# A change to a kernel

A Trainium2 kernel in raw Bass. Each change is traced through the code before it is run; then its result is given, and at the end why.

## The inputs

The reference program's inputs, by name, type and shape:

~~~text
x: float32 [2, 1024, 256]
cond_1024: float32 [2, 256]
L0_cond_Wx: float32 [256, 1024]
L0_cond_Wh: float32 [256, 1024]
L0_cond_b: float32 [1024]
L1_cond_W_router: float32 [8, 512]
L1_cond_router_bias: float32 [8]
L1_cond_s_w1: float32 [2, 512, 256]
L1_cond_s_w3: float32 [2, 512, 256]
L1_cond_s_w2: float32 [2, 256, 512]
L1_cond_r_w1: float32 [8, 256, 256]
L1_cond_r_w2: float32 [8, 256, 256]
~~~

## The kernel

This version passes the check below. Parts that the changes do not touch are left out, as marked.

~~~python
from contextlib import ExitStack
import numpy as np
import concourse.bass as bass
from concourse import mybir
ALU = mybir.AluOpType
ACT = mybir.ActivationFunctionType
F32 = mybir.dt.float32
F16 = mybir.dt.float16
U32 = mybir.dt.uint32
AX = mybir.AxisListType
P = 128
B, T, D = 2, 1024, 256
KC = D // P
H4 = 4 * D
MC = H4 // P
HC = KC * B
GATES = MC * B
G, F, O, I = range(4)
PARTS = 2
LOW_COPIES, HIGH_COPIES = 12, 7
APART = 16
EARLY = 2
BESIDE = 384
LO = 2.0 ** 12
NTOK = B * T
BANK = 512
TS = 64
TT = TS * B
NT = T // TS
HS = 8
PIECES = TS // HS
NE = 8
FSH = 1024
NQ = FSH // P
HR = 256
RC = HR // P
F_OF, G_OF, C_OF = 1, 2, 3
I_OF, O_OF = 1, 2
TF_OF, TO_OF, TC_OF = 1, 2, 3
LOGITS = 1
LT = 3
UP1 = {3 * q + 2: q for q in range(NQ)}
UP3 = {3 * q + 3: q for q in range(NQ)}
SILU = {3 * q + 3: q for q in range(NQ)}
TIMES = {3 * q + 4: q for q in range(NQ)}
DOWN_SH = {3 * q + 7 if q < NQ - 1 else 3 * q + 8: q for q in range(NQ)}
SPREAD = {26: (0, 1), 34: (2, 3), 43: (4, 5), 47: (6,), 49: (7,)}
ROUTED = (27, 30, 35, 39, 44, 48, 52, 56)
UP_R0 = {s: e for e, s in enumerate(ROUTED)}
UP_R1 = {s + 1: e for e, s in enumerate(ROUTED)}
GATE = {s + 2: e for e, s in enumerate(ROUTED)}
DOWN_R0 = {s + 2: e for e, s in enumerate(ROUTED[1:] + (ROUTED[-1] + 2,))}
DOWN_R1 = {s + 1: e for s, e in DOWN_R0.items()}
LAST = max(DOWN_R1)
MF = MC // 2
XW_FIRST = [(1, m) for m in range(MC)] + [(n, m) for n in range(2, NT) for m in range(MF)]
TERMS = ((0, 0), (0, 1), (1, 0))
PIECES_XW = [(m, c, j) for m in range(MF, MC) for c in range(KC) for j in range(len(TERMS))]
PER = KC * len(TERMS)
XW = {0: PIECES_XW[:PER], 4: PIECES_XW[PER:2 * PER]}
XW.update({5 + i: [p] for i, p in enumerate(PIECES_XW[2 * PER:])})
XW_END = {s: p[-1][0] for s, p in XW.items() if p[-1][1:] == (KC - 1, len(TERMS) - 1)}
XMAX_N = 256
NX, NW = KC * NTOK // XMAX_N, KC * H4 // XMAX_N
MAX_OF = NX + NW
TOP_ROW = MAX_OF + 2
SCALES = MAX_OF + 9
HI = {SCALES + 7 + i: i for i in range(NW)}
LO_OF = {SCALES + 8 + i: i for i in range(2 * NW)}
SPLIT_HI, SPLIT_LO = (60, 21), ((61, 63), (23, 26))
STAGE_AT = 6
WARM_UP, ROW_AT, ALL_AT = 56, 3, 5
ROUTER, ROUTER_AT = 26, 4
BETWEEN = (5, 8, 11, 14)
EDGE = {0: 2, 1: 1, TS - 1: 3}
LATE_BANKS, LAG, WARM = 5, 2, 8
def router_at(s):
    return s - ROUTER_AT + sum(b < s for b in BETWEEN)
def cond_resid_kernel(nc, xT, condT, wx, wh, bT, wr, rb, sw1, sw3, sw2, rw1, rw2, eye, iota, outT):
    with ExitStack() as ctx:
        def sb(name, shape, dt=F32):
            return ctx.enter_context(nc.sbuf_tensor(name, shape, dt))
        def sem(name):
            return ctx.enter_context(nc.semaphore(name))
        def bank(name, n=1):
            return ctx.enter_context(nc.psum_tensor(name, [P, n * BANK], F32))
        gates = bank("gates", 4)
        up_sh, up_rt, acc_lg, xw_next = (bank(n) for n in ("up_sh", "up_rt", "acc_lg", "xw_next"))
        def beside(q, n, at=BESIDE):
            return gates[:, q * BANK + at:q * BANK + at + n]
        parts = [beside(q, HC * PARTS, 0) for q in range(4)]
        i_sum, o_sum = (parts[q].rearrange("p (c j) -> p c j", j=PARTS)[:, :, PARTS - 1] for q in (I, O))
        gf_seed = gates.rearrange("p (q n) -> p q n", n=BANK)[:, 0:O, 0:HC * PARTS]
        g_sum, f_sum = (beside(q, HC * PARTS) for q in (G, F))
        tf = beside(F, HC, BESIDE + 32)
        fac, cs = (beside(I, HC * 3, BESIDE + 32 * j).rearrange("p (c j) -> p c j", j=3) for j in (0, 1))
        tc = beside(I, HC, BESIDE + 64)
        xw_first = [xw_next[:, 0:TT], up_rt[:, 0:TT]]
        a1, a3 = up_sh[:, 0:TT], up_rt[:, 0:TT]
        acc = acc_lg[:, 0:KC * TT]
        logits = acc_lg[:, KC * TT:KC * TT + NE]
        gb_ps = [up_sh[:, j * TT:(j + 1) * TT] for j in range(4)]
        late_up = [(up_sh, up_rt, xw_next, gates[:, 0:BANK], gates[:, BANK:2 * BANK])[j % LATE_BANKS][:, 0:2 * TT] for j in range(NE + NQ)]
        late_gb = [gates[:, 2 * BANK + e * TT:2 * BANK + (e + 1) * TT] for e in range(NE)]
        x_sb = sb("x_sb", [P, KC, NTOK + 2 * TT])
        xw = sb("xw", [P, (T + TS) * GATES])
        cond_sb = sb("cond_sb", [P, HC])
# ... lines 108 to 112 left out
        wx_part = [sb("wx_hi", [P, KC, H4], F16), sb("wx_lo", [P, KC, H4], F16)]
        x_part = [sb("x_hi", [P, KC, TT], F16), sb("x_lo", [P, KC, TT], F16)]
        b_sb = sb("b_sb", [P, MC])
        b_twice = sb("b_twice", [P, KC])
# ... lines 117 to 135 left out
        largest = sb("largest", [P, MAX_OF])
        first_banks = (up_sh, up_rt, xw_next, gates[:, O * BANK:(O + 1) * BANK])
        wh_times_lo = xw[:, TS * GATES:TS * GATES + KC * H4].rearrange("p (k n) -> p k n", k=KC)
        hw0 = sb("hw0", [P, GATES])
# ... lines 140 to 146 left out
        to = sb("to", [P, HC])
# ... lines 148 to 150 left out
        h_part = sb("h_part", [P, 2, KC, HS * B])
        x_new = sb("x_new", [P, KC, TT])
        xt = sb("xt", [P, KC, TT])
        rt = sb("rt", [P, 10, NE])
# ... lines 155 to 163 left out
        hid_rt = sb("hid_rt", [P, 2, RC, TT])
        osb = sb("osb", [P, KC, TT])
        def late(j, n=1):
            return xw[:, j * TT:(j + n) * TT]
        late_th, late_uu, late_hs = ([late(3 * q + j) for q in range(NQ)] for j in range(3))
        late_ge, late_hr = ([late(3 * NQ + 4 * e + 2 * j, 2).rearrange("p (c t) -> p c t", c=RC) for e in range(NE)] for j in range(2))
        s_lw, s_xw0, s_x = sem("wh_loaded"), sem("wx_loaded"), sem("x_loaded")
        s_in, s_mw = sem("router_loaded"), sem("moe_weights_loaded")
        s_scale, s_hi, s_lo = sem("scales_ready"), sem("weights_hi_ready"), sem("weights_lo_ready")
        s_xmax, s_wxs = sem("x_looked_over"), sem("wx_scale_ready")
        s_parts, s_xpart = sem("next_x_hi_ready"), sem("next_x_in_parts")
        s_link, s_own = sem("vector_setup_step"), sem("vector_step_done")
        s_setup = sem("vector_setup_done")
        s_lw0, s_eye, s_warm = sem("first_half_of_wh_loaded"), sem("eye_loaded"), sem("zeros_ready")
        s_row, s_one, s_top = sem("maxima_in_one_row"), sem("largest_of_all"), sem("largest_on_all_partitions")
        s_xwp0, s_xwc0 = sem("first_xw_product"), sem("first_xw_copied")
        s_hhi, s_hlo = sem("h_hi_ready"), sem("h_lo_ready")
        s_mul, s_mulio, s_sum, s_tanh = sem("f_g_multiplied"), sem("i_o_multiplied"), sem("f_g_c_summed"), sem("f_o_c_tanh")
        s_scan, s_seeded = sem("scan_operands_ready"), sem("i_seeds_in_place")
        s_piece, s_staged, s_added = sem("piece_of_steps_done"), sem("piece_staged"), sem("h_added_to_x")
        s_xt = sem("tile_copied")
        s_xwp, s_xwe = sem("xw_product"), sem("xw_copied")
        s_cond = sem("cond_spread")
        s_lg, s_lc, s_lt = sem("logits"), sem("logits_clamped"), sem("logits_tanh")
        s_chain = sem("vector_router_step")
        s_gate = sem("gates_ready")
        s_up, s_up3, s_act = sem("up_for_scalar"), sem("up_w3_done"), sem("activated")
        s_hs, s_hr = sem("shared_hidden_step"), sem("routed_hidden_ready")
        s_dn = sem("mixture_summed")
        s_gb = sem("late_gates_spread")
        s_fin, s_st, s_free = sem("tile_finished"), sem("tile_stored"), sem("output_buffer_free")
        def wx_slice(w, i, n):
            w = w[:].rearrange("p k g -> p (k g)")
            return w[:, i * KC * H4 // n:(i + 1) * KC * H4 // n]
        def take_back(eng, s, n):
            eng.wait_ge(s, n)
            eng.sem_inc(s, -n)
        block = ctx.enter_context(nc.Block())
        @block.sync
        def _(sp):
            sp.dma_start(wh_sb[:, 0, :], wh[:, 0, :]).then_inc(s_lw0, 16)
            for dst, src in ((wh_sb[:, 1, :], wh[:, 1, :]), (cond_sb[:], condT)):
                sp.dma_start(dst, src).then_inc(s_lw, 16)
            for dst, src in ((x_sb[:, :, 0:TT], xT[:, :, 0:TT]), (wx_sb[:], wx), (b_sb[:], bT)):
                sp.dma_start(dst, src).then_inc(s_xw0, 16)
            for dst, src in ((wr_sb[:], wr), (rb_sb[:], rb), (iota_sb[:], iota)):
                sp.dma_start(dst, src).then_inc(s_in, 16)
            sp.dma_start(x_sb[:, :, TT:NTOK], xT[:, :, TT:NTOK]).then_inc(s_x, 16)
            for dst, src in ((sw1_sb, sw1), (sw3_sb, sw3), (sw2_sb, sw2), (rw1_sb, rw1), (rw2_sb, rw2)):
                sp.dma_start(dst[:], src).then_inc(s_mw, 16)
            for n in range(NT - 1):
                sp.sem_inc(s_free, 1)
                take_back(sp, s_fin, KC)
                sp.dma_start(outT[:, :, n * TT:(n + 1) * TT], osb[:]).then_inc(s_st, 16)
                take_back(sp, s_st, 16)
            sp.sem_inc(s_free, 1)
            for c in range(KC):
                sp.wait_ge(s_fin, c + 1)
                sp.dma_start(outT[:, c, (NT - 1) * TT:NTOK], osb[:, c, :]).then_inc(s_st, 16)
            sp.wait_ge(s_st, 16 * KC)
        @block.gpsimd
        def _(pool):
            g = nc.gpsimd
            g.memset(x_sb[:, :, NTOK:NTOK + 2 * TT], 0.0).then_inc(s_added, 1)
            g.memset(xw[:, T * GATES:(T + TS) * GATES], 0.0).then_inc(s_added, 1)
            pool.wait_ge(s_added, 1)
            g.tensor_tensor(x_new[:, 0, 0:B], x_sb[:, 0, NTOK:NTOK + B], x_sb[:, 0, NTOK + B:NTOK + 2 * B], ALU.add).then_inc(s_added, 1)
            pool.wait_ge(s_xwc0, MC + 1)
            take_back(pool, s_added, 3)
            def stage(q, first):
                g.tensor_tensor(seeds[:, q % 2, :, :, 1].rearrange("p s g -> p (s g)"), xw[:, first],
                                unit.broadcast_to([P, HS * GATES]), ALU.mult).then_inc(s_staged, 1)
            def piece(q, tile):
                pool.wait_ge(s_piece, 2 * q + 1)
                first = tile * (TS * GATES) + ((q + 1) * HS + 1) * GATES
                stage(q + 1, slice(first, first + HS * GATES))
                pool.wait_ge(s_piece, 2 * q + 2)
                g.tensor_tensor(h_part[:, q % 2].rearrange("p k (s b) -> p k s b", b=B),
                                h32[:, q % 2, :, :].rearrange("p s (k b) -> p k s b", b=B),
                                half_lo.rearrange("p (k s b) -> p k s b", k=1, s=1).broadcast_to([P, KC, HS, B]),
                                ALU.mult).then_inc(s_added, 1)
                pool.wait_ge(s_added, 2 * q + 1)
                g.tensor_tensor(x_new[:, :, q * HS * B:(q + 1) * HS * B], h_part[:, q % 2],
                                x_sb[:, :, tile * TT + q * HS * B:tile * TT + (q + 1) * HS * B], ALU.add).then_inc(s_added, 1)
            def finish():
                pool.wait_ge(s_added, 2 * PIECES)
                g.tensor_copy(xt[:], x_new[:]).then_inc(s_xt, 1)
                take_back(pool, s_piece, 2 * PIECES)
                take_back(pool, s_added, 2 * PIECES)
            for q in range(PIECES):
                piece(q, 0)
            finish()
            for it in range(1, NT - 1):
                for q in range(PIECES):
                    piece(q, it)
                finish()
            for q in range(PIECES - 1):
                piece(q, NT - 1)
        @block.scalar
        def _(act):
            activation = nc.scalar.activation
            nc.scalar.dma_start(eye_sb[:], eye).then_inc(s_eye, 16)
            nc.scalar.preload_act_table(ACT.Gelu)
            act.wait_ge(s_scale, 4)
            for dst, src, by in ((wh_hi[:, :, 0:D], wh_sb[:, :, 0:D], wh_g), (wh_times_lo[:, :, 0:D], wh_sb[:, :, 0:D], wh_g_lo),
                                 (wh_hi[:, :, D:H4], wh_sb[:, :, D:H4], s_wh),
                                 (wh_times_lo[:, :, D:2 * D], wh_sb[:, :, D:2 * D], s_wh_lo),
                                 (wh_small[:], wh_hi[:, :, 2 * D:H4], 1.0 / LO)):
                if dst.dtype is F16 and src.dtype is F16:
                    act.wait_ge(s_hi, 4)
                activation(dst, src, ACT.Identity, scale=by).then_inc(s_hi, 1)
            act.wait_ge(s_scale, 5)
            by_unit = nc.scalar.alloc_register("by_unit")
            nc.scalar.reg_load(by_unit, to_tanh[0:1, :].bitcast(U32))
            def last_of(sums):
                return sums.rearrange("p (c j) -> p c j", j=PARTS)[:, :, PARTS - 1]
            def lstm(s):
                act.wait_ge(s_sum, 3 * s + F_OF)
                activation(tf, last_of(f_sum), ACT.Tanh, scale=by_unit).then_inc(s_tanh, 1)
                act.wait_ge(s_sum, 3 * s + G_OF)
                activation(addend[:, :, 0:2], last_of(g_sum).rearrange("p (c o) -> p c o", o=1).broadcast_to([P, HC, 2]),
                           ACT.Tanh, scale=by_unit).then_inc(s_scan, 1)
                act.wait_ge(s_mulio, 2 * s + I_OF)
                activation(fac[:, :, 1], i_sum, ACT.Tanh, scale=by_unit).then_inc(s_scan, 1)
                act.wait_ge(s_mulio, 2 * s + O_OF)
                activation(to[:], o_sum, ACT.Tanh, scale=by_unit).then_inc(s_tanh, 1)
                act.wait_ge(s_sum, 3 * s + C_OF)
                activation(tc, cs[:, :, 2], ACT.Tanh, scale=0.5).then_inc(s_tanh, 1)
            def first_tile(s):
                if s < len(XW_FIRST):
                    n, m = XW_FIRST[s]
                    if s == 0:
                        act.wait_ge(s_lo, 3)
                    act.wait_ge(s_xwp, s + 1)
                    activation(xw[:, n * TS * GATES:(n + 1) * TS * GATES].rearrange("p (t g) -> p t g", g=GATES)[:, :, m * B:(m + 1) * B],
                               xw_first[s % 2].rearrange("p (t b) -> p t b", b=B), ACT.Identity,
                               bias=b_twice[:, m:m + 1] if m < KC else b_sb[:, m:m + 1], scale=2.0 if m < KC else 1.0).then_inc(s_xwe, 1)
                if s in HI:
                    if HI[s] == 0:
                        act.wait_ge(s_wxs, 1)
                    activation(wx_slice(wx_part[0], HI[s], NW), wx_slice(wx_sb, HI[s], NW), ACT.Identity, scale=s_wx).then_inc(s_hi, 1)
            def mixture(s, xw_at=None):
                if s == LT:
                    act.wait_ge(s_lc, 1)
                    activation(rt[:, 1, :], rt[:, 0, :], ACT.Tanh, scale=-1.0 / 64).then_inc(s_lt, 1)
                if s in UP1:
                    act.wait_ge(s_up, UP1[s] + 1)
                    activation(th[:], a1, ACT.Tanh, scale=0.5).then_inc(s_act, 1)
                if s in XW_END and xw_at is not None:
                    m = XW_END[s]
                    act.wait_ge(s_xwp, m - MF + 1)
                    activation(xw_at[:, :, m * B:(m + 1) * B], xw_next[:, 0:TT].rearrange("p (t b) -> p t b", b=B), ACT.Identity,
                               bias=b_sb[:, m:m + 1], scale=xw_scale[:, 0:1]).then_inc(s_xwe, 1)
                if s in UP_R1:
                    act.wait_ge(s_up, NQ + UP_R1[s] + 1)
                    activation(ge[:], up_rt[:, 0:RC * TT].rearrange("p (c t) -> p c t", c=RC), ACT.Gelu).then_inc(s_act, 1)
            def split_hi(tile):
                activation(x_part[0][:], x_sb[:, :, (tile + 2) * TT:(tile + 3) * TT], ACT.Identity, scale=s_xin).then_inc(s_parts, 1)
            for s in range(TS):
                lstm(s)
                first_tile(s)
                if s == SPLIT_HI[0]:
                    split_hi(0)
            take_back(act, s_sum, 3 * TS)
            take_back(act, s_mulio, 2 * TS)
            take_back(act, s_xwp, len(XW_FIRST))
            for it in range(1, NT):
                xw_at = xw[:, (it + 1) * (TS * GATES):(it + 2) * (TS * GATES)].rearrange("p (t g) -> p t g", g=GATES)
                for s in range(TS):
                    lstm(s)
                    mixture(s, xw_at)
                    if s == SPLIT_HI[1] and it < NT - 1:
                        split_hi(it)
                take_back(act, s_sum, 3 * TS)
                take_back(act, s_mulio, 2 * TS)
                take_back(act, s_up, NQ + NE)
                take_back(act, s_xwp, MC - MF)
                take_back(act, s_lc, 1)
            act.wait_ge(s_lc, 1)
            activation(rt[:, 1, :], rt[:, 0, :], ACT.Tanh, scale=-1.0 / 64).then_inc(s_lt, 1)
            for e in range(NE):
                act.wait_ge(s_up, e + 1)
                activation(late_ge[e], late_up[e].rearrange("p (c t) -> p c t", c=RC), ACT.Gelu).then_inc(s_act, 1)
            for q in range(NQ):
                act.wait_ge(s_up, NE + q + 1)
                activation(late_th[q], late_up[NE + q][:, 0:TT], ACT.Tanh, scale=0.5).then_inc(s_act, 1)
        @block.vector
        def _(dve):
            v = nc.vector
            done = [0]
            def by_batch(columns):
                return columns.rearrange("p (k b) -> p k b", b=B)
            def link(ins):
                done[0] += 1
                ins.then_inc(s_link, 1)
                dve.wait_ge(s_link, done[0])
            def power(stage, at, top):
                if stage == 0:
                    ins = v.tensor_scalar(scale[:, 0, at], top, 2.0 ** -40, None, ALU.max)
                if stage == 1:
                    ins = v.tensor_scalar(scale[:, 1, at].bitcast(U32), scale[:, 0, at].bitcast(U32), 0x7F800000, None, ALU.bitwise_and)
                if stage == 2:
                    ins = v.reciprocal(scale[:, 2, at], scale[:, 1, at])
                if stage == 3:
                    ins = v.tensor_scalar(scale[:, 3, at], scale[:, 2, at], 2.0 ** 13, None, ALU.mult)
                link(ins)
            v.memset(x_part[1][:], 0.0).then_inc(s_warm, 1)
            link(v.memset(wx_part[1][:, 0, 0:BESIDE], 0.0))
            link(v.memset(seeds[:], 0.0))
            link(v.memset(part_fac[:, :, 0], 0.0))
            link(v.memset(part_fac[:, :, 1], 1.0 / LO))
            link(v.memset(ones[:], 1.0))
            link(v.memset(c_now[:], 0.0))
            link(v.memset(half_lo, 0.5 / LO))
            link(v.memset(hh[:], 0.0))
            dve.wait_ge(s_lw0, 16)
            v.tensor_reduce(wmax[:, 0:1], wh_sb[:, 0, :], AX.X, ALU.max, apply_absolute_value=True).then_inc(s_setup, 1)
            dve.wait_ge(s_lw, 32)
            v.tensor_reduce(wmax[:, 1:2], wh_sb[:, 1, :], AX.X, ALU.max, apply_absolute_value=True).then_inc(s_setup, 1)
            dve.wait_ge(s_row, 1)
            v.tensor_reduce(largest_of[:, 0:1], wh_row, AX.X, ALU.max).then_inc(s_one, 1)
# ... lines 385 to 402 left out
            def first_xw(m):
                dve.wait_ge(s_xwp0, m + 2)
                v.tensor_scalar(xw[:, 0:TS * GATES].rearrange("p (t g) -> p t g", g=GATES)[:, :, m * B:(m + 1) * B],
                                first_banks[m % len(first_banks)][:, 0:TT].rearrange("p (t b) -> p t b", b=B),
                                b_sb[:, m:m + 1], 2.0 if m < KC else 1.0, ALU.add, ALU.mult).then_inc(s_xwc0, 1)
            def lo_of(lo, hi, at):
                dve.wait_ge(s_hi, at)
                v.scalar_tensor_tensor(wh_lo[:, :, lo:hi], wh_hi[:, :, lo:hi], -LO, wh_times_lo[:, :, lo:hi],
                                       ALU.mult, ALU.add).then_inc(s_lo, 1)
            for m in range(MC):
# ... lines 413 to 419 left out
                if m == 5:
                    lo_of(D, 2 * D, 4)
            dve.wait_ge(s_xwc0, MC)
            v.tensor_tensor(xw[:, 0:GATES], xw[:, 0:GATES], hw0[:], ALU.add).then_inc(s_xwc0, 1)
            dve.wait_ge(s_lg, 1)
            link(v.tensor_copy(tpart[:], logits))
            dve.wait_ge(s_xwc0, MC + 1)
            for q in range(4):
                ins = v.tensor_scalar(parts[q].rearrange("p (c j) -> p c j", j=PARTS)[:, :, 1], xw[:, q * HC:(q + 1) * HC], unit, None,
# ... lines 429 to 491 left out
            def mixture(s, tile, ch):
# ... lines 493 to 515 left out
                for c, step in enumerate((LAST, LAST + 1)):
                    if s == step:
                        if c == 0:
                            dve.wait_ge(s_dn, tile)
                            dve.wait_ge(s_free, tile)
                        v.tensor_tensor(osb[:, c, :], acc[:, c * TT:(c + 1) * TT], xt[:, c, :], ALU.add).then_inc(s_fin, 1)
            def summed(dst, q):
                return v.tensor_tensor_scan(dst, part_fac[:].rearrange("p c j -> p (c j)"), parts[q], 0.0, ALU.mult, ALU.add)
            def lstm(s, tile, ch=None, final=False):
# ... lines 525 to 535 left out
                if final:
                    for c in range(KC):
                        v.scalar_tensor_tensor(x_new[:, c, TT - HS * B:TT - B].rearrange("p (s b) -> p s b", b=B),
                                               h32[:, piece % 2, 0:HS - 1, c * B:(c + 1) * B], half_lo,
                                               x_sb[:, c, NTOK - HS * B:NTOK - B].rearrange("p (s b) -> p s b", b=B),
                                               ALU.mult, ALU.add).then_inc(s_xt, 1)
                else:
# ... lines 543 to 554 left out
                if final:
                    dve.wait_ge(s_own, 2 * n + 2)
                    v.scalar_tensor_tensor(x_new[:, :, TT - B:TT], by_batch(h_now), half_lo, x_sb[:, :, NTOK - B:NTOK],
                                           ALU.mult, ALU.add).then_inc(s_xt, 1)
                    return
# ... lines 560 to 567 left out
            def first_tile(s):
                if s == 0:
                    dve.wait_ge(s_x, 16)
                if s < MAX_OF:
                    k, t = divmod(s * XMAX_N, NTOK)
                    src = x_sb[:, k, t:t + XMAX_N] if s < NX else wx_slice(wx_sb, s - NX, NW)
                    v.tensor_reduce(largest[:, s:s + 1], src, AX.X, ALU.max, apply_absolute_value=True).then_inc(s_xmax, 1)
                if s == MAX_OF:
                    dve.wait_ge(s_xmax, MAX_OF)
# ... lines 577 to 596 left out
            def split_lo(k, tile):
                dve.wait_ge(s_parts, tile + 1)
                ins = v.scalar_tensor_tensor(x_part[1][:, k, :], x_sb[:, k, (tile + 2) * TT:(tile + 3) * TT], s_xin,
                                             x_part[0][:, k, :], ALU.mult, ALU.subtract)
                if k == KC - 1:
                    ins.then_inc(s_xpart, 1)
# ... lines 603 to 607 left out
            ch = [0]
            for it in range(1, NT):
                for s in range(TS):
                    lstm(s, it, ch, it == NT - 1 and s == TS - 1)
                    mixture(s, it, ch)
                    if s in SPLIT_LO[1] and it < NT - 1:
                        split_lo(SPLIT_LO[1].index(s), it)
            late_done, late_acts = [ch[0]], (NT - 1) * (NQ + NE)
            def late_link(ins, wait=True):
                late_done[0] += 1
                ins.then_inc(s_chain, 1)
                if wait:
                    dve.wait_ge(s_chain, late_done[0])
            dve.wait_ge(s_lg, NT + 1)
            late_link(v.tensor_tensor(t0, logits, tpart[:], ALU.add))
            v.tensor_scalar(lg, t0, 80.0, -80.0, ALU.min, ALU.max).then_inc(s_lc, 1)
            dve.wait_ge(s_lt, NT)
            late_link(v.tensor_scalar(num, nl, 1.0, None, ALU.add), False)
            late_link(v.tensor_scalar(dn, nl, -1.0, 1.0, ALU.mult, ALU.add))
# ... lines 627 to 639 left out
            late_link(v.scalar_tensor_tensor(mask, iota_sb[:], if8[:, 1:2], t1, ALU.is_equal, ALU.add))
            late_link(v.tensor_tensor(t0, sg, mask, ALU.mult))
            late_link(v.tensor_reduce(total, t0, AX.X, ALU.add))
            late_link(v.tensor_scalar(guarded, total, 1e-9, None, ALU.add), False)
            late_link(v.tensor_scalar(share, total, 1e-9, 0.25, ALU.is_gt, ALU.mult), False)
            late_link(v.tensor_scalar(half, total, 1e-9, 0.125, ALU.is_le, ALU.mult))
            late_link(v.reciprocal(inverse, guarded), False)
            late_link(v.tensor_scalar(t1, mask, half, None, ALU.mult))
            late_link(v.tensor_tensor(weight, inverse, share, ALU.mult))
            v.scalar_tensor_tensor(gfull[:], t0, weight, t1, ALU.mult, ALU.add).then_inc(s_gate, 1)
            def shared(q):
                dve.wait_ge(s_act, late_acts + NE + q + 1)
                v.scalar_tensor_tensor(late_uu[q], late_th[q], 1.0, late_up[NE + q][:, 0:TT], ALU.add, ALU.mult).then_inc(s_hs, 1)
                dve.wait_ge(s_hs, 2 * q + 1)
                v.scalar_tensor_tensor(late_hs[q], late_uu[q], 1.0 / 16, late_up[NE + q][:, TT:2 * TT], ALU.mult, ALU.mult).then_inc(s_hs, 1)
            def routed(e):
                dve.wait_ge(s_gb, 1)
                v.tensor_tensor(late_hr[e], late_ge[e], late_gb[e].rearrange("p (c t) -> p c t", c=1).broadcast_to([P, RC, TT]),
                                ALU.mult).then_inc(s_hr, 1)
            for q in range(NQ):
                if q == NQ - 1:
                    routed(NE - 2)
                    routed(NE - 1)
                shared(q)
                if 1 <= q < NQ - 1:
                    routed(q - 1)
            dve.wait_ge(s_free, NT)
            dve.wait_ge(s_dn, NT)
            for c in range(KC):
                v.tensor_tensor(osb[:, c, :], acc[:, c * TT:(c + 1) * TT], x_new[:, c, :], ALU.add).then_inc(s_fin, 1)
        @block.tensor
        def _(pe):
            mm = nc.tensor.matmul
            def copies(q, m, n):
                at = gates[:, q * BANK:q * BANK + n * APART].rearrange("p (r w) -> p r w", w=APART)
                return at[:, :, m * B * PARTS:(m + 1) * B * PARTS].rearrange("p r (b j) -> p r b j", j=PARTS)
            def low(q):
                n = LOW_COPIES
                for m in range(KC):
                    for c in range(KC):
                        mm(copies(q, m, n)[:, :, :, 0], wh_lo[:, c, (q * KC + m) * P:(q * KC + m + 1) * P],
                           hh[:, c, 1:2, :].broadcast_to([P, n, B]), start=False, stop=False, skip_group_check=True)
            def high(q, n):
                for m in range(KC):
                    for c in range(KC):
                        last = mm(copies(q, m, n)[:, :, :, 0:2],
                                  wh_hi[:, c, (q * KC + m) * P:(q * KC + m + 1) * P],
                                  hh[:, c, :, :].rearrange("p (r j) b -> p r b j", r=1).broadcast_to([P, n, B, 2]),
                                  start=False, stop=True, skip_group_check=True)
                return last
            def one_column(q, blocks):
                for m, c in blocks:
                    w = slice((q * KC + m) * P, (q * KC + m + 1) * P)
                    for part, half in ((wh_lo[:, c, w], 1), (wh_hi[:, c, w], 1)):
                        mm(copies(q, m, LOW_COPIES)[:, :, :, 1], part, hh[:, c, half:half + 1, :].broadcast_to([P, LOW_COPIES, B]),
                           start=False, stop=False, skip_group_check=True)
            def and_low(q, n):
                for m in range(KC):
                    for c in range(KC):
                        w = slice(((q - O) * KC + m) * P, ((q - O) * KC + m + 1) * P)
                        last = mm(copies(q, m, n)[:, :, :, 1], wh_small[:, c, w], hh[:, c, 0:1, :].broadcast_to([P, n, B]),
                                  start=False, stop=True, skip_group_check=True)
                return last
            def beside_up(n):
                for j in range(n):
                    mm(up_sh[:, TT:BANK], wh_hi[:, 0, j * P:(j + 1) * P], wh_hi[:, 1, 0:BANK - TT], start=True, stop=True)
            def product(ps, w, at):
                for c in range(KC):
                    last = mm(ps, w[:, c, at:at + P], xt[:, c, :], start=(c == 0), stop=(c == KC - 1))
                return last
            def down(w, hid, first, last):
                for k in range(KC):
                    ins = mm(acc[:, k * TT:(k + 1) * TT], w[:, k * P:(k + 1) * P], hid, start=(first and k == 0), stop=last,
                             skip_group_check=True)
                return ins
            def mixture(s, tile):
                if s == LOGITS:
                    take_back(pe, s_xt, 1)
                    for c in range(KC):
                        last = mm(logits, xt[:, c, :], wr_sb[:, c, :], start=(c == 0), stop=(c == KC - 1))
                    last.then_inc(s_lg, 1)
                if s in UP1:
# ... lines 722 to 734 left out
                if s in SPREAD:
# ... lines 736 to 740 left out
                    for ex in SPREAD[s]:
                        mm(gb_ps[ex % 4], gfull[:, ex:ex + 1].broadcast_to([P, P]), eye_sb[:], start=True, stop=True)
                if s in UP_R0:
                    ex = UP_R0[s]
# ... lines 745 to 747 left out
                        pe.wait_ge(s_hs, 2 * NQ)
                    product(up_rt[:, 0:TT], rw1_sb, ex * HR)
                if s in UP_R1:
                    ex = UP_R1[s]
                    product(up_rt[:, TT:2 * TT], rw1_sb, ex * HR + P).then_inc(s_up, 1)
                for step, half_of in ((DOWN_R0, 0), (DOWN_R1, 1)):
                    if s in step:
                        ex = step[s]
                        pe.wait_ge(s_hr, ex + 1)
                        last = down(rw2_sb[:, ex * RC + half_of, :], hid_rt[:, ex % 2, half_of, :], False, s == LAST)
                        if s == LAST:
                            last.then_inc(s_dn, 1)
                if tile < NT:
                    copied = len(XW_FIRST) + (tile - 1) * (MC - MF)
                    if s == 0:
                        take_back(pe, s_xpart, 1)
                    for m, c, j in XW.get(s, []):
                        first, final = (c, j) == (0, 0), (c, j) == (KC - 1, len(TERMS) - 1)
                        if first:
                            pe.wait_ge(s_xwe, copied + m - MF)
                        of_w, of_x = TERMS[j]
                        last = mm(xw_next[:, 0:TT], wx_part[of_w][:, c, m * P:(m + 1) * P], x_part[of_x][:, c, :],
                                  start=first, stop=final)
                        if final:
                            last.then_inc(s_xwp, 1)
            pe.wait_ge(s_link, 1)
            for q in range(4):
                mm(gates[:, q * BANK:q * BANK + BESIDE], wx_part[1][:, 0, 0:P], wx_part[1][:, 0, 0:BESIDE], start=True, stop=True)
            pe.wait_ge(s_warm, 1)
            for _ in range(WARM_UP):
                mm(up_sh[:, 0:TT], x_part[1][:, 0, :], x_part[1][:, 1, :], start=True, stop=True)
            def to_row(row, j, at):
                return mm(row[:, j * P:(j + 1) * P], wmax[:, at:at + 1], eye_sb[:], start=True, stop=True)
            def to_all(top, at, n):
                mm(top, ones[:], largest_of[:, at:at + n], start=True, stop=True).then_inc(s_top, 1)
            pe.wait_ge(s_lw0, 16)
            pe.wait_ge(s_lw, 32)
            for m in range(MC):
                if m == ROW_AT:
                    pe.wait_ge(s_eye, 16)
                    pe.wait_ge(s_setup, 2)
                    to_row(wh_row, 0, 0)
                    to_row(wh_row, 1, 1).then_inc(s_row, 1)
                if m == ALL_AT:
                    pe.wait_ge(s_one, 1)
                    to_all(wh_top, 0, 1)
                for c in range(KC):
                    last = mm(acc_lg[:, m * B:(m + 1) * B], wh_sb[:, c, m * P:(m + 1) * P],
                              cond_sb[:, c * B:(c + 1) * B], start=(c == 0), stop=(c == KC - 1))
            last.then_inc(s_xwp0, 1)
            pe.wait_ge(s_scale, 1)
            pe.wait_ge(s_xw0, 48)
            for m in range(MC):
                if m >= len(first_banks):
                    pe.wait_ge(s_xwc0, m - len(first_banks) + 1)
                for c in range(KC):
                    last = mm(first_banks[m % len(first_banks)][:, 0:TT], wx_sb[:, c, m * P:(m + 1) * P], x_sb[:, c, 0:TT],
                              start=(c == 0), stop=(c == KC - 1))
                last.then_inc(s_xwp0, 1)
            pe.wait_ge(s_in, 16 * 3)
            pe.wait_ge(s_cond, 1)
            for c in range(KC):
                last = mm(logits, cexp[:, c, :], wr_sb[:, KC + c, :], start=(c == 0), stop=(c == KC - 1))
            last.then_inc(s_lg, 1)
            def lstm(s, tile):
                blocks = [(m, c) for m in range(KC) for c in range(KC)]
                n = tile * TS + s
                pe.wait_ge(s_hhi, n + 1)
                low(F)
                low(G)
                one_column(O, blocks[:EARLY // 2])
                pe.wait_ge(s_hlo, n + 1)
                high(F, 1).then_inc(s_mul, 1)
                high(G, HIGH_COPIES).then_inc(s_mul, 1)
                pe.wait_ge(s_seeded, n)
                one_column(I, blocks)
                and_low(I, 1).then_inc(s_mulio, 1)
                one_column(O, blocks[EARLY // 2:])
                and_low(O, 1).then_inc(s_mulio, 1)
            def first_tile(s):
                if s < len(XW_FIRST):
                    n, m = XW_FIRST[s]
                    if s >= 2:
                        pe.wait_ge(s_xwe, s - 1)
                    for c in range(KC):
                        last = mm(xw_first[s % 2], wx_sb[:, c, m * P:(m + 1) * P], x_sb[:, c, n * TT:(n + 1) * TT],
                                  start=(c == 0), stop=(c == KC - 1))
                    last.then_inc(s_xwp, 1)
                if s == TOP_ROW:
                    pe.wait_ge(s_setup, 4)
                    to_row(x_row, 0, 2)
                if s == TOP_ROW + 1:
                    to_row(x_row, 1, 3).then_inc(s_row, 1)
                if s == TOP_ROW + 5:
                    pe.wait_ge(s_one, 2)
                    to_all(x_top, 1, 2)
            for s in range(TS):
                if s == 0:
                    pe.wait_ge(s_hhi, 1)
                    pe.sem_inc(s_mul, 2)
                    pe.sem_inc(s_mulio, 2)
                    pe.wait_ge(s_x, 16)
                else:
                    if s == 1:
                        pe.wait_ge(s_lo, 3)
                        pe.wait_ge(s_hi, 5)
                    lstm(s, 0)
                first_tile(s)
            pe.wait_ge(s_mw, 16 * 5)
            pe.wait_ge(s_lo, 3 + len(LO_OF))
            for it in range(1, NT):
                for s in range(TS):
                    lstm(s, it)
                    mixture(s, it)
                    if s in EDGE:
                        beside_up(EDGE[s])
                take_back(pe, s_hs, 2 * NQ)
                take_back(pe, s_hr, NE)
            late_acts = (NT - 1) * (NQ + NE)
            beside_up(WARM)
            def late_product(ps, w, at):
                for c in range(KC):
                    last = mm(ps, w[:, c, at:at + P], x_new[:, c, :], start=(c == 0), stop=(c == KC - 1))
                return last
            def routed_up(e):
                if e >= LATE_BANKS:
                    pe.wait_ge(s_act, late_acts + e - LATE_BANKS + 1)
                late_product(late_up[e][:, 0:TT], rw1_sb, e * HR)
                late_product(late_up[e][:, TT:2 * TT], rw1_sb, e * HR + P).then_inc(s_up, 1)
            def shared_up(q):
                if q < LATE_BANKS:
                    pe.wait_ge(s_act, late_acts + NE + q - LATE_BANKS + 1)
                else:
                    pe.wait_ge(s_hs, 2 * (q - LATE_BANKS) + 2)
                late_product(late_up[NE + q][:, 0:TT], sw1_sb, q * P)
                late_product(late_up[NE + q][:, TT:2 * TT], sw3_sb, q * P).then_inc(s_up, 1)
            def shared_down(q):
                pe.wait_ge(s_hs, 2 * q + 2)
                for c in range(KC):
                    ins = mm(acc[:, c * TT:(c + 1) * TT], sw2_sb[:, q, c * P:(c + 1) * P], late_hs[q], start=(q == 0 and c == 0),
                             stop=(q == NQ - 1), skip_group_check=True)
                if q == NQ - 1:
                    ins.then_inc(s_dn, 1)
            def routed_down(e):
                pe.wait_ge(s_hr, e + 1)
                for half_of in range(RC):
                    for c in range(KC):
                        mm(acc[:, c * TT:(c + 1) * TT], rw2_sb[:, e * RC + half_of, c * P:(c + 1) * P], late_hr[e][:, half_of, :],
                           start=False, stop=False, skip_group_check=True)
            take_back(pe, s_xt, KC + 1)
            pe.wait_ge(s_added, 2 * (PIECES - 1))
            for c in range(KC):
                last = mm(logits, x_new[:, c, :], wr_sb[:, c, :], start=(c == 0), stop=(c == KC - 1))
            last.then_inc(s_lg, 1)
            for e in range(NE):
                routed_up(e)
            for q in range(NQ):
                shared_up(q)
                if q == LAG - 1:
                    pe.wait_ge(s_gate, 1)
                    for e in range(NE):
                        last = mm(late_gb[e], gfull[:, e:e + 1].broadcast_to([P, P]), eye_sb[:], start=True, stop=True)
                    last.then_inc(s_gb, 1)
                if q >= LAG:
                    shared_down(q - LAG)
# ... lines 913 to 917 left out
def kernel(x, cond_1024, L0_cond_Wx, L0_cond_Wh, L0_cond_b, L1_cond_W_router, L1_cond_router_bias,
# ... lines 919 to 921 left out
    def rows(a):
        a = np.asarray(a)
        return np.ascontiguousarray(a.reshape(a.shape[0] // P, P, -1).transpose(1, 0, 2))
    def gate_order(a):
        i, f, o, g = np.split(np.asarray(a), 4, axis=-1)
        return np.concatenate([g, f, o, i], axis=-1)
    s_w1, s_w3, s_w2, r_w1, r_w2 = (np.asarray(a) for a in (L1_cond_s_w1, L1_cond_s_w3, L1_cond_s_w2, L1_cond_r_w1, L1_cond_r_w2))
    arrays = {
        "xT": rows(np.asarray(x).transpose(2, 1, 0).reshape(D, NTOK)),
        "condT": rows(np.asarray(cond_1024).T).reshape(P, HC),
        "wx": rows(gate_order(L0_cond_Wx)),
# ... lines 933 to 945 left out
    args = [nc.dram_tensor(n, a.shape, mybir.dt.from_np(a.dtype), kind="ExternalInput").ap() for n, a in arrays.items()]
    args.append(nc.dram_tensor("outT", (P, KC, NTOK), F32, kind="ExternalOutput").ap())
    cond_resid_kernel(nc, *args)
    r = run_bass_kernel_spmd(nc, [arrays], core_ids=[0])
    got = r.results[0]["outT"]
    return np.ascontiguousarray(got.transpose(1, 0, 2).reshape(D, T, B).transpose(2, 1, 0))
~~~

## The check

Each version is built for the chip and then run in the instruction-level simulator with its race detector on. The run must end, and the outputs must be finite and agree with the reference within bounds. A version can fail by a data race, a semaphore race, a deadlock, NaN or inf, wrong values, a read of memory that it has not written, or a refusal by the build. The simulator fills memory that was never written with NaN and refuses most reads of bytes that still belong to an earlier tile.

## Change 1, to the kernel above

~~~diff
--- before.py
+++ after.py
@@ -69,7 +69,8 @@
 LO_OF = {SCALES + 8 + i: i for i in range(2 * NW)}
 SPLIT_HI, SPLIT_LO = (60, 21), ((61, 63), (23, 26))
 STAGE_AT = 6
-WARM_UP, ROW_AT, ALL_AT = 56, 3, 5
+WARM_UP, ROW_AT, ALL_AT = 28, 3, 5
+FILL_X, FILL_STEP = 8, 16
 ROUTER, ROUTER_AT = 26, 4
 BETWEEN = (5, 8, 11, 14)
 EDGE = {0: 2, 1: 1, TS - 1: 3}
@@ -190,7 +191,7 @@
         s_up, s_up3, s_act = sem("up_for_scalar"), sem("up_w3_done"), sem("activated")
         s_hs, s_hr = sem("shared_hidden_step"), sem("routed_hidden_ready")
         s_dn = sem("mixture_summed")
-        s_gb = sem("late_gates_spread")
+        s_gb, s_second = sem("late_gates_spread"), sem("second_half_finished")
         s_fin, s_st, s_free = sem("tile_finished"), sem("tile_stored"), sem("output_buffer_free")
         def wx_slice(w, i, n):
             w = w[:].rearrange("p k g -> p (k g)")
@@ -217,9 +218,8 @@
                 sp.dma_start(outT[:, :, n * TT:(n + 1) * TT], osb[:]).then_inc(s_st, 16)
                 take_back(sp, s_st, 16)
             sp.sem_inc(s_free, 1)
-            for c in range(KC):
-                sp.wait_ge(s_fin, c + 1)
-                sp.dma_start(outT[:, c, (NT - 1) * TT:NTOK], osb[:, c, :]).then_inc(s_st, 16)
+            sp.wait_ge(s_fin, 1)
+            sp.dma_start(outT[:, 0, (NT - 1) * TT:NTOK], osb[:, 0, :]).then_inc(s_st, 16)
             sp.wait_ge(s_st, 16 * KC)
         @block.gpsimd
         def _(pool):
@@ -347,6 +347,8 @@
             for q in range(NQ):
                 act.wait_ge(s_up, NE + q + 1)
                 activation(late_th[q], late_up[NE + q][:, 0:TT], ACT.Tanh, scale=0.5).then_inc(s_act, 1)
+            act.wait_ge(s_second, 1)
+            nc.scalar.dma_start(outT[:, 1, (NT - 1) * TT:NTOK], osb[:, 1, :]).then_inc(s_st, 16)
         @block.vector
         def _(dve):
             v = nc.vector
@@ -666,7 +668,7 @@
             dve.wait_ge(s_free, NT)
             dve.wait_ge(s_dn, NT)
             for c in range(KC):
-                v.tensor_tensor(osb[:, c, :], acc[:, c * TT:(c + 1) * TT], x_new[:, c, :], ALU.add).then_inc(s_fin, 1)
+                v.tensor_tensor(osb[:, c, :], acc[:, c * TT:(c + 1) * TT], x_new[:, c, :], ALU.add).then_inc((s_fin, s_second)[c], 1)
         @block.tensor
         def _(pe):
             mm = nc.tensor.matmul
@@ -774,8 +776,10 @@
             for q in range(4):
                 mm(gates[:, q * BANK:q * BANK + BESIDE], wx_part[1][:, 0, 0:P], wx_part[1][:, 0, 0:BESIDE], start=True, stop=True)
             pe.wait_ge(s_warm, 1)
-            for _ in range(WARM_UP):
-                mm(up_sh[:, 0:TT], x_part[1][:, 0, :], x_part[1][:, 1, :], start=True, stop=True)
+            def zeros(n):
+                for _ in range(n):
+                    mm(up_sh[:, 0:KC * TT], x_part[1][:, 0, :], x_part[1][:].rearrange("p k t -> p (k t)"), start=True, stop=True)
+            zeros(WARM_UP)
             def to_row(row, j, at):
                 return mm(row[:, j * P:(j + 1) * P], wmax[:, at:at + 1], eye_sb[:], start=True, stop=True)
             def to_all(top, at, n):
@@ -795,6 +799,7 @@
                     last = mm(acc_lg[:, m * B:(m + 1) * B], wh_sb[:, c, m * P:(m + 1) * P],
                               cond_sb[:, c * B:(c + 1) * B], start=(c == 0), stop=(c == KC - 1))
             last.then_inc(s_xwp0, 1)
+            zeros(FILL_X)
             pe.wait_ge(s_scale, 1)
             pe.wait_ge(s_xw0, 48)
             for m in range(MC):
@@ -843,6 +848,8 @@
                     to_all(x_top, 1, 2)
             for s in range(TS):
                 if s == 0:
+                    pe.wait_ge(s_xwc0, 5)
+                    zeros(FILL_STEP)
                     pe.wait_ge(s_hhi, 1)
                     pe.sem_inc(s_mul, 2)
                     pe.sem_inc(s_mulio, 2)
~~~

### Trace

1. The hunks in order.
- Constants: `WARM_UP` goes from 56 to 28. `FILL_X = 8` and `FILL_STEP = 16` are new.
- Semaphores: `s_second` is new.
- Sync: the last tile's store keeps only column c=0. `wait_ge(s_st, 16 * KC)` stays.
- Scalar: a new wait on `s_second`, then a store of `osb[:, 1, :]` that increments `s_st`.
- Vector: the last two adds increment `s_fin` for c=0 and `s_second` for c=1.
- Tensor: `zeros(n)` replaces the warm-up loop and writes `up_sh[:, 0:256]`, formerly 0:128.
- Tensor: `zeros(FILL_X)` runs before `pe.wait_ge(s_scale, 1)`.
- Tensor: `pe.wait_ge(s_xwc0, 5)` and `zeros(FILL_STEP)` run at s=0 of tile 0.

2. Operands of `zeros`. `x_part[1]` is F16 `[128, 2, 128]`. The stationary operand is `[128, 128]`, and the moving operand after `"p k t -> p (k t)"` is `[128, 256]` with unit step. The output is 256 fp32 columns, 1024 bytes of one 2 KiB bank. The Trainium skill's PSUM page allows 512 columns per matmul within one bank, so this fits. Both operands are 16-bit, as before.

3. Are the source bytes written? `v.memset(x_part[1][:], 0.0).then_inc(s_warm, 1)` covers both k halves. `pe.wait_ge(s_warm, 1)` stands before the first `zeros`, and the later calls follow on the same queue. The next printed write of `x_part[1]` is `split_lo`, at s=61 of tile 0 at the earliest. It waits on `s_parts`, raised by Scalar at s=60. Scalar's `lstm(60)` needs `s_mulio` from PE's `lstm(60)`, issued after `zeros(FILL_STEP)`, and matmuls complete in order. The zeros are therefore read before they are replaced.

4. Warm-up in `up_sh`. It is the first use of that bank on PE, and no other engine has been given a signal about it. Any later PE write of the bank follows in order. The columns 128:256 now also hold zeros, and `start=True` clears the bank's bits only. The later up-projection and `beside_up` matmuls do not rely on older contents: `beside_up` has `start=True`, and so does the first matmul of every `product`.

5. `FILL_X` against the first xW products. The eight matmuls come after the `hw0` matmuls into `acc_lg` and before `first_banks[0] = up_sh` is written for m=0. That product opens with `start=(c == 0)` on the same engine, so its sum is not disturbed. Vector reads `up_sh` for m=0 only after `s_xwp0 >= 2`, which that later product raises.

6. Could `FILL_X` hit something Vector is still reading in `up_sh`? At m=3 PE writes `wh_row`, and at m=5 `wh_top`. `pe.wait_ge(s_one, 1)` at m=5 shows that Vector's reduction of `wh_row` has finished. The reader of `wh_top` is not closed by that wait. It is presumably the scale chain that leads to `s_scale`, and the fill runs before `pe.wait_ge(s_scale, 1)`. If `wh_top` lay in bank `up_sh`, a TensorE write and a Vector read would meet there unordered. The definitions of `wh_row`, `wh_top`, `x_row` and `x_top` are in lines left out, so the bank cannot be established here.

7. What the printed lines do say about that bank. `wh_row` is read while PE goes on writing `acc_lg` for m=3 and 4, so a bank other than `acc_lg` is needed. `x_row` is written at s=26 and 27 of tile 0, when `xw_next` and `up_rt` alternate under `xw_first`. It therefore wants `up_sh` or `acc_lg`. Separate names for two rows of equal width hint at different places, which would suit `wh_*` in `up_rt` or `xw_next`; that is a hint only. No fault is shown, and the point stays open.

8. `FILL_STEP`. Bank `up_sh` is `first_banks[0]`, used for m=0 and m=4. The printed increments of `s_xwc0` are one per `first_xw(m)`, then one for the `hw0` addition, giving MC + 1 = 9. With m ascending on the in-order Vector queue, the value 5 means m=0..4 have completed, so the read of `up_sh` for m=4 is over. Products m=5, 6, 7 lie in `up_rt`, `xw_next` and `gates` bank O, which the fill does not touch. The loop body around `first_xw` is partly left out, but PE's own `pe.wait_ge(s_xwc0, m - 4 + 1)` at m=4..7, waiting for 1..4, uses the same count.

9. Can that wait block? All eight products and the conditioning logits have been issued before it. Vector needs `s_xwp0` up to 6 for m=4, which PE has already provided; its `lo_of` waits need `s_hi` from Scalar, which needs the scales and not a later PE step. `s_xwc0` is never lowered in the printed lines. After the fill PE waits for `s_hhi`, as formerly. Around the fill, `first_tile(0)` writes `xw_next`, and `x_row` comes 26 steps later on the same queue.

10. The last store. Sync raises `s_free` 15 times in its loop and once more, reaching NT = 16. Vector waits `s_free >= 16` before either final add, so tile 14's store has left `osb`. By then `take_back(sp, s_fin, KC)` has lowered `s_fin` to 0. The c=0 add makes it 1, and `sp.wait_ge(s_fin, 1)` can be met by that increment only. The c=1 add raises `s_second` to 1, attached to the add itself, and Scalar waits for it before its DMA. Column 1 is thus complete before it is read.

11. `s_st` with two issuers. Its earlier uses go 16, back to 0, on Sync. Scalar's DMA can increment only after `s_second`, which follows `s_free = 16`, which Sync raised after the last `take_back(sp, s_st, 16)`. No lowering is concurrent with the new increment. Two DMAs share the semaphore, and the DMA page warns that partial counts mix. Here only the full 32 is awaited, so both have landed. Scalar's queue takes a plain store, as it took the load of `eye`. Its preceding activations are all ahead in order and need nothing from this store.

12. Weighing. The store split and the second fill close on printed lines: `dve.wait_ge(s_free, NT)` and `pe.wait_ge(s_xwc0, 5)`. The riskiest new access is `zeros(FILL_X)` writing `up_sh` ahead of `pe.wait_ge(s_scale, 1)`. `s_one` closes only the row, and the place of `wh_top` is unseen. With no printed overlap the forecast is a pass; should it fail, a race on that bank would be met first.

Verdict before the run: it passes the check (chance of passing: 68 in 100).

### Result

The version passed the check. It also gave the right result on a Trainium2 chip.

## Why change 1 passed

A near version failed with a semaphore race:

~~~text
SemaphoreRace: Activation (I-12249) waits for semaphore $150 tile_finished >= 2 but is not ordered after SP (I-153) (decremented it to 0), which can make it false again: on hardware the wait may pass before that, after it, or never.
~~~

From that version to this one:

~~~diff
--- before.py
+++ after.py
@@ -192,5 +192,5 @@
         s_hs, s_hr = sem("shared_hidden_step"), sem("routed_hidden_ready")
         s_dn = sem("mixture_summed")
-        s_gb = sem("late_gates_spread")
+        s_gb, s_second = sem("late_gates_spread"), sem("second_half_finished")
         s_fin, s_st, s_free = sem("tile_finished"), sem("tile_stored"), sem("output_buffer_free")
         def wx_slice(w, i, n):
@@ -348,5 +348,5 @@
                 act.wait_ge(s_up, NE + q + 1)
                 activation(late_th[q], late_up[NE + q][:, 0:TT], ACT.Tanh, scale=0.5).then_inc(s_act, 1)
-            act.wait_ge(s_fin, KC)
+            act.wait_ge(s_second, 1)
             nc.scalar.dma_start(outT[:, 1, (NT - 1) * TT:NTOK], osb[:, 1, :]).then_inc(s_st, 16)
         @block.vector
@@ -669,5 +669,5 @@
             dve.wait_ge(s_dn, NT)
             for c in range(KC):
-                v.tensor_tensor(osb[:, c, :], acc[:, c * TT:(c + 1) * TT], x_new[:, c, :], ALU.add).then_inc(s_fin, 1)
+                v.tensor_tensor(osb[:, c, :], acc[:, c * TT:(c + 1) * TT], x_new[:, c, :], ALU.add).then_inc((s_fin, s_second)[c], 1)
         @block.tensor
         def _(pe):
~~~

The place most easily broken is the hand-over of `osb[:, 1, :]` to Scalar for the last store. In the near version Scalar waited with `act.wait_ge(s_fin, KC)`. The Vector engine brings `s_fin` to 2 once per tile, and for every tile but the last Sync lowers it again with `take_back(sp, s_fin, KC)`.

Nothing printed orders Scalar behind that lowering. Its last waits are on `s_up`, raised by matmuls. Only Vector waits on `dve.wait_ge(s_free, NT)`, after its last shared and routed hidden steps, and none of those matmuls waits for anything that Vector does after it. So the wait could be met by tile 14's 2 before Sync took it back, and column 1 would be stored before the final add. The message names exactly this: Activation waits for `tile_finished >= 2`, unordered after SP's decrement to 0. That SP (I-153) is the lowering for n = 14 is likely, not printed.

In this version `s_second` is raised only by the c = 1 add, through `(s_fin, s_second)[c]`, and is never lowered. `act.wait_ge(s_second, 1)` therefore has one possible source, which itself follows `s_free = 16`. Sync's `wait_ge(s_fin, 1)` is safe because Sync itself did the lowering earlier.

The rule, from the message: a wait must be ordered with any decrement that can make it false again.

The trace in hindsight. Step 10 decided it: 15 increments in the loop plus one give `s_free` = 16, `s_fin` is back at 0, and `s_second` has a single increment. Step 11 correctly covers `s_st`, whose full 32 is awaited. The trace did not say that waiting on `s_fin` from Scalar would race; it only showed that the new name does not.

Steps 6 and 7 rest on left-out lines and a guess about the banks of `wh_top` and `x_row`. The pass settles that the race detector found no conflict from `zeros(FILL_X)` in this run; the banks remain unprinted. The chip's right result is one reported run and does not by itself prove that ordering.

To carry over. When a store moves to another engine, check that the semaphore it waits on is not one that a third party counts down for earlier rounds; trace whether the new waiter is ordered after the last of those decrements.
